# A change to a kernel

A Trainium2 kernel in raw Bass. Each change is traced through the code before it is run; then its result is given, and at the end why.

## The inputs

From the reference program:

~~~python
kernel_name = 'mk_audio_tower_d1_tok_aud1d512_r4_2ed2b3'
~~~

The reference program's inputs, by name, type and shape:

~~~text
x: float32 [64, 5000]
L0_tok_weight: float32 [16, 5000, 128]
L0_tok_bias: float32 [16, 128]
L0_tok_mask: float32 [5000, 128]
L0_attn_W_dq: float32 [128, 64]
L0_attn_W_uq: float32 [64, 128]
L0_attn_W_qr: float32 [64, 16]
L0_attn_W_dkv: float32 [128, 85]
L0_attn_W_ukv: float32 [85, 256]
L0_attn_W_kr: float32 [128, 16]
L0_attn_W_o: float32 [128, 128]
L0_attn_q_ln_g: float32 [64]
L0_attn_q_ln_b: float32 [64]
L0_attn_kv_ln_g: float32 [85]
L0_attn_kv_ln_b: float32 [85]
L0_ffn_gate_w: float32 [64, 128]
L0_ffn_w1: float32 [64, 128, 64]
L0_ffn_w3: float32 [64, 128, 64]
L0_ffn_w2: float32 [64, 64, 128]
L0_ffn_sw1: float32 [128, 128]
L0_ffn_sw3: float32 [128, 128]
L0_ffn_sw2: float32 [128, 128]
~~~

## The kernel

This version passes the check below. Parts that the changes do not touch are left out, as marked.

~~~python
import math
from contextlib import ExitStack
from itertools import islice
import numpy as np
import concourse.bass as bass
from concourse import mybir
ALU = mybir.AluOpType
ACT = mybir.ActivationFunctionType
AX = mybir.AxisListType
F32 = mybir.dt.float32
BF16 = mybir.dt.bfloat16
U32 = mybir.dt.uint32
I32 = mybir.dt.int32
P = 128
B, S, G, D = 64, 16, 5000, 128
NCH = 2 * B * (S // 2) // P
GC = G // P
GREM = G - GC * P
UC = GC // 3
UNITS = 6
RING = 2 * UNITS
NH, DH, R = 8, 16, 2
DK = DH + R
QP, KVP, RD = D // 2, 2 * D // 3, D // 8
E, H = 64, 64
SLOTS, SLOTS2 = 64, 32
NCH1 = 6
ROWS = (E * SLOTS, E * SLOTS2)
PAIRS = E // 2
PG = 4
GROUPS1, GROUPS = ROWS[0] // (PG * P), sum(ROWS) // (PG * P)
EARLY = 3
ROUTE_SCALE = 2.5
CAP = 256
LEAD = 3
POOL_MORE = 3
HALVES = ((0, 7), (7, 13))
QUARTERS = ((0, 4), (4, 7), (7, 10), (10, 13))
EPS = 1e-5
NEG = -3.0e38
SCALE = 1.0 / math.sqrt(DK)
FAR = 100000.0
C_ID, C_IOTA, C_COS, C_SIN, C_W = 0, 128, 192, 208, 224
M_BEFORE, M_UPTO, M_SAME, M_W = 0, P, 2 * P, 3 * P
def EXPERTS(g):
    slots = SLOTS if g < GROUPS1 else SLOTS2
    count = PG * P // slots
    return (g if g < GROUPS1 else g - GROUPS1) * count, count, slots
def T_BANK(g):
    return 0 if g < GROUPS1 else (0, 2)[g % 2]
def U_BANK(g):
    return (1, 5)[g % 2]
def Y_BANK(g):
    return 7 if g < GROUPS1 else (7, 6)[g % 2]
def shape_constants():
    c = np.zeros((P, C_W), np.float32)
    c[:, C_ID:C_ID + P] = np.eye(P)
    c[:, C_IOTA:C_IOTA + E] = np.arange(E)
    c[:, C_COS:C_COS + S] = np.cos(np.arange(S))
    c[:, C_SIN:C_SIN + S] = np.sin(np.arange(S))
    return c
def order_masks():
    half, batch = np.arange(P) // B, np.arange(P) % B
    m = np.zeros((P, M_W), np.float32)
    m[:, M_BEFORE:M_BEFORE + P] = batch[:, None] < batch[None, :]
    m[:, M_UPTO:M_UPTO + P] = batch[:, None] <= batch[None, :]
    m[:, M_SAME:M_SAME + P] = batch[:, None] * 2 + half[:, None] < batch[None, :] * 2 + half[None, :]
    return m
def tower_kernel(nc, x, tok_w, tok_b, tok_mask, W_dq, W_uq, W_qr, W_dkv, W_ukv, W_kr, W_o,
                 q_ln_g, q_ln_b, kv_ln_g, kv_ln_b, gate_w, w1, w3, w2, sw1, sw3, sw2, consts, masks, out):
    with ExitStack() as ctx:
        def sb(name, shape, dt=F32):
            return ctx.enter_context(nc.sbuf_tensor(name, shape, dt))
        def sem(name):
            return ctx.enter_context(nc.semaphore(name))
        xs_dram, ys_dram = ([nc.dram_tensor(f"expert_{name}_{r + 1}", (ROWS[r], D), F32, kind="Internal").ap()
                             for r in range(2)] for name in ("inputs", "outputs"))
        bank = [ctx.enter_context(nc.psum_tensor(f"bank{i}", [P, 512], F32)) for i in range(8)]
        ring = sb("ring", [P, RING * UC * D])
        mask = sb("mask", [P, GC * D])
        w13 = sb("w13", [P, E, 2, H])
        w2p = sb("w2p", [P, PAIRS, D])
        xT = sb("xT", [P, GC * B])
        xrem = sb("xrem", [P, B])
        cst = sb("cst", [P, C_W])
# ... lines 86 to 96 left out
        half = sb("half", [P, 2])
# ... lines 98 to 121 left out
        flag_i = sb("flag_i", [P, 1], I32)
        msum = sb("msum", [P, NCH, E], BF16)
        rank = sb("rank", [P, 2])
        slot = sb("slot", [P, NCH, 2])
        far = sb("far", [P, 2])
        s_idx = sb("scatter_index", [P, NCH, 2], U32)
        g_idx = sb("gather_index", [P, NCH, 2], U32)
        wrem = w2p[0:GREM + 1, 0:S, :]
        def ring_view(a, n):
            return ring[:, a:a + n]
        xs = ring_view(0, sum(ROWS) * D // P).rearrange("p (i d) -> p i d", d=D)
        ys = ring_view(6144, sum(ROWS) * D // P).rearrange("p (i d) -> p i d", d=D)
        yg = ring_view(12288, 2 * NCH * D).rearrange("p (i d) -> p i d", d=D)
        zeros = ring_view(12288, E * SLOTS2 * D // P)
        xsT = [ring_view(14336 + 512 * i, 512) for i in range(2)]
        hT = [ring_view(15360 + 256 * i, 256) for i in range(2)]
        sil = [ring_view(15872 + 256 * i, 256) for i in range(2)]
        gt = [ring_view(16384 + 256 * i, 256) for i in range(2)]
        sw13 = ring_view(16896, 2 * D).rearrange("p (a d) -> p a d", a=2)
        sw2s = ring_view(17152, D)
        fin = ring_view(17280, NCH * D).rearrange("p (j d) -> p j d", d=D)
        ssil, shs = ring_view(18304, 512), ring_view(18816, 512)
        xst = w13[0:B].rearrange("p e a h -> p (e a h)")[:, 0:G]
        wo, gw, mrem = hres[:, NCH - 1, :], hres[:, NCH - 2, :], hres[:, NCH - 3, :]
        xn = qkn[:, 0:D]
        rjunk = prod[:, 0:2 * E].rearrange("p (k e) -> p k e", k=2)
        m_in = ring_view(0, M_W)
        m_bf = ring_view(512, M_W // 2).bitcast(BF16)
        sel_bf = ring_view(1024, NCH * E // 2).bitcast(BF16).rearrange("p (j e) -> p j e", e=E)
        pick = ring_view(1536, E)
        gates = ring_view(2048, NCH * E).rearrange("p (j e) -> p j e", e=E)
        f_sil = ring_view(3072, 2 * H).rearrange("p (a h) -> p a h", h=H)
        f_mid = ring_view(3328, 2 * H)
        f_midT = ring_view(3584, P)
        ident = cst[:, C_ID:C_ID + P]
        iota = cst[:, C_IOTA:C_IOTA + E]
        s_x, s_cst, s_rem, s_mrem = sem("x_in"), sem("cst_in"), sem("rem_in"), sem("mrem_in")
        s_pw, s_qw, s_tw, s_sw = sem("proj_w_in"), sem("qkv_w_in"), sem("turned_w_in"), sem("shared_w_in")
# ... lines 160 to 167 left out
        s_masked, s_pmask, s_remm, s_tok = sem("piece_masked"), sem("unit_masked_pool"), sem("rem_masked"), sem("third_summed")
        s_hres = sem("h_kept")
        s_var_h, s_var_qk, s_var_h2 = sem("variance_h"), sem("variance_qk"), sem("variance_h2")
        s_rstd_h, s_rstd_qk, s_rstd_h2 = sem("rstd_h"), sem("rstd_qk"), sem("rstd_h2")
        s_xn, s_xnT, s_xnTs, s_proj = sem("xn"), sem("xn_transposed"), sem("xnT_copied"), sem("projected")
        s_qkn, s_qkT, s_qkTs, s_qkv, s_kv = (sem("qk_normed"), sem("qk_transposed"), sem("qkT_copied"), sem("qkv"),
                                             sem("qkv_copied"))
        s_sc, s_p, s_o, s_oT, s_oTs, s_att = (sem("scores"), sem("probs"), sem("heads"), sem("o_transposed"),
                                              sem("oT_copied"), sem("attended"))
        s_xf, s_xfT, s_xfTs, s_gate = sem("xf"), sem("xf_transposed"), sem("xfT_copied"), sem("gate_logits")
        s_sel, s_count, s_rank, s_slot, s_scat = (sem("selected"), sem("counted_before"), sem("ranked"), sem("slots"),
                                                  [sem("scattered_1"), sem("scattered_2")])
        s_top, s_exp, s_gidx = sem("top2"), sem("top2_exp"), sem("gather_slots")
        s_sh1, s_ssil, s_shs, s_sh2, s_shared = (sem("shared_up"), sem("shared_silu"), sem("shared_mid"),
                                                 sem("shared_down"), sem("shared_added"))
        s_t1, s_xsT, s_m1, s_sil, s_hT, s_m2, s_ys = (
            sem("xs_transposed"), sem("xsT_copied"), sem("up"), sem("silu"), sem("mid"), sem("down"), sem("y_copied"))
        s_yout = [sem("y_out_1"), sem("y_out_2")]
        s_yg = [sem(f"y_gathered{j}") for j in range(NCH)]
        s_fin, s_out = sem("final"), sem("out")
        s_total, s_flag = sem("expert_totals"), sem("flag")
        s_fm, s_fsel, s_fpos, s_fgate = sem("order_masks_in"), sem("full_selected"), sem("full_positions"), sem("full_gates")
        s_f1, s_fsil, s_fmid, s_ft, s_fT, s_f2, s_facc = (sem("full_up"), sem("full_silu"), sem("full_mid"),
            sem("full_transposed"), sem("full_midT"), sem("full_down"), sem("full_added"))
        s_fg = sem("full_product")
        s_dve, s_pool = sem("vector_chain"), sem("gpsimd_chain")
        tw = tok_w[:, 0:GC * P, :].rearrange("e (p c) n -> e p (c n)", c=GC)
        tm = tok_mask[0:GC * P, :].rearrange("(p c) n -> p (c n)", c=GC)
        def pool_units(j):
            return (2, 4) if POOL_MORE <= j < NCH - 1 else (4,)
        def halves(units):
            return [(q, a, b) for t in range(3) for a, b in HALVES for q in (2 * t, 2 * t + 1) if q in units]
        def vector_pieces(j):
            return halves([q for q in range(UNITS) if q not in pool_units(j)])
        def pool_pieces(j):
            return halves(pool_units(j))
        def masked_until(pieces, j, last):
            return sum(len(pieces(i)) for i in range(j)) + pieces(j).index(last) + 1
        def unit(j, q, a=0, b=UC):
            r = (j % 2) * UNITS + q
            return ring[:, (r * UC + a) * D:(r * UC + b) * D]
        block = ctx.enter_context(nc.Block())
        @block.sync
        def _(sp):
            for j in range(NCH):
                for q in range(UNITS):
# ... lines 214 to 217 left out
                    if j >= 2:
                        sp.wait_ge(s_tok, 3 * (j - 2) + t + 1)
                    sp.dma_start(unit(j, q), tw[2 * j + par, :, t * UC * D:(t + 1) * UC * D]).then_inc(
                        s_ring[(j % 2) * UNITS + q], 16)
                    if j == 0 and q == 0:
# ... lines 223 to 227 left out
            sp.wait_ge(s_xTp, 5)
            sp.dma_start(w13[:, :, 0, :], w1.rearrange("e d h -> d e h")).then_inc(s_w13, 16)
            sp.dma_start(w13[:, :, 1, :], w3.rearrange("e d h -> d e h")).then_inc(s_w13, 16)
            sp.wait_ge(s_tok, 3 * NCH)
            sp.dma_start(sw13[:, 0, :], sw1).then_inc(s_sw, 16)
            sp.dma_start(sw13[:, 1, :], sw3).then_inc(s_sw, 16)
            sp.dma_start(sw2s, sw2).then_inc(s_sw, 16)
            for par in range(2):
                sp.dma_start(w2p[64 * par:64 * par + 64], w2[par::2].rearrange("i h d -> h i d")).then_inc(s_w2, 16)
            sp.wait_ge(s_zsrc, 2)
            sp.dma_start(xs_dram[1].rearrange("(p r) d -> p (r d)", p=P), zeros).then_inc(s_zero[1], 16)
            for r in range(2):
                groups = range(GROUPS1) if r == 0 else range(GROUPS1, GROUPS)
                sp.wait_ge(s_scat[r], 16 * 2 * (NCH1 if r == 0 else NCH - NCH1))
                for i in groups[::2]:
                    sp.dma_start(xs[:, PG * i:PG * (i + 2), :],
                                 xs_dram[r][512 * (i - groups[0]):512 * (i + 2 - groups[0]), :].rearrange("(i p) d -> p i d", p=P)).then_inc(s_xs[i // 2], 16)
                for g in groups:
                    sp.wait_ge(s_ys, g + 1)
                    sp.dma_start(ys_dram[r][512 * (g - groups[0]):512 * (g + 1 - groups[0]), :].rearrange("(i p) d -> p i d", p=P),
                                 ys[:, PG * g:PG * g + PG, :]).then_inc(s_yout[r], 16)
            def write_out():
                for i in range(NCH // 2):
                    sp.wait_ge(s_fin, 2 * i + 2)
                    for par in range(2):
                        sp.dma_start(out[:, 4 * i + par:4 * i + 4:2, :],
                                     fin[64 * par:64 * par + 64, 2 * i:2 * i + 2, :]).then_inc(s_out, 16)
            write_out()
            sp.wait_ge(s_out, 16 * NCH)
            full = sp.value_load(flag_i[0:1, 0:1], min_val=0, max_val=1)
            with sp.If(full == 1):
                sp.wait_ge(s_yout[0], 16 * GROUPS1)
                sp.dma_start(m_in, masks).then_inc(s_fm, 16)
                sp.wait_ge(s_facc, 1 + NCH * PAIRS)
                for par in range(2):
                    sp.dma_start(out[:, par::2, :], fin[64 * par:64 * par + 64]).then_inc(s_out, 16)
                sp.wait_ge(s_out, 16 * (NCH + 2))
        @block.gpsimd
        def _(pool):
            pool.memset(prod[:, 0:2048], 0.0).then_inc(s_zsrc, 1)
            pool.memset(half[:], -0.5).then_inc(s_pool, 1)
            pool.wait_ge(s_ones, 1)
            pool.affine_select(out=ltri[:], in_=ones[:], pattern=[[1, P]], compare_op=ALU.is_ge, fill=0.0,
                               base=-1, channel_multiplier=-1).then_inc(s_ltri, 1)
            pool.wait_ge(s_pool, 1)
            def root(s_var, n, a, b, s_rstd):
                pool.wait_ge(s_var, n)
                pool.tensor_tensor(rstd[:, a:b], mv[:, a:b, 1], half[:, 0:b - a], ALU.pow).then_inc(s_rstd, 1)
            def mask_piece(j, n):
                if j >= NCH or n >= len(pool_pieces(j)):
                    return
                q, a, b = pool_pieces(j)[n]
                pool.wait_ge(s_ring[(j % 2) * UNITS + q], 16 * (j // 2 + 1))
                if j == 0:
                    pool.wait_ge(s_mask[q // 2], 16)
                m = (q // 2) * UC
                pool.tensor_tensor(unit(j, q, a, b), unit(j, q, a, b), mask[:, (m + a) * D:(m + b) * D],
                                   ALU.mult).then_inc(s_pmask, 1)
            def root_h(j):
                root(s_var_h, j + 1, 0, 1, s_rstd_h)
            def root_qk(j):
                root(s_var_qk, j + 1, 1, 3, s_rstd_qk)
            def root_h2(j):
                root(s_var_h2, j + 1, 3, 4, s_rstd_h2)
            def scatter(j):
                if j == 0:
                    pool.wait_ge(s_zero[0], 32)
                if j == NCH1:
                    pool.wait_ge(s_zero[1], 16)
                pool.wait_ge(s_slot, j + 1)
                for k in range(2):
                    pool.indirect_dma_start(
                        out=xs_dram[j // NCH1], out_offset=bass.IndirectOffsetOnAxis(ap=s_idx[:, j, k:k + 1], axis=0),
                        in_=xf[:, j, :], in_offset=None, bounds_check=ROWS[j // NCH1] - 1, oob_is_err=False).then_inc(s_scat[j // NCH1], 16)
            for c in range(NCH):
                b, d = c - 2, c - 3
                mask_piece(c, 0)
                if d >= 0:
                    root_h2(d)
                if b >= 0:
                    root_qk(b)
                mask_piece(c, 1)
                mask_piece(c, 2)
                if d >= 0:
                    scatter(d)
                mask_piece(c, 3)
                if c >= 1:
                    root_h(c - 1)
            def mid(g):
                pool.wait_ge(s_sil, g + 1)
                if g >= 2:
                    pool.wait_ge(s_m2, g - 1)
                pool.tensor_tensor(hT[g % 2], sil[g % 2], gt[g % 2], ALU.mult).then_inc(s_hT, 1)
            root_h2(NCH - 3)
            root_qk(NCH - 2)
            root_h(NCH - 1)
            scatter(NCH - 3)
            pool.wait_ge(s_tok, 3 * NCH)
            pool.memset(zeros, 0.0).then_inc(s_zsrc, 1)
            root_qk(NCH - 1)
            root_h2(NCH - 2)
            scatter(NCH - 2)
            for g in range(0, EARLY):
                mid(g)
            root_h2(NCH - 1)
            scatter(NCH - 1)
            for g in range(EARLY, GROUPS1):
                mid(g)
            for r in range(2):
                pool.wait_ge(s_gidx, r + 1)
                pool.wait_ge(s_yout[r], 16 * (GROUPS1 if r == 0 else GROUPS - GROUPS1))
                for j in range(NCH1) if r == 0 else range(NCH1, NCH):
                    for k in range(2):
                        pool.indirect_dma_start(
                            out=yg[:, 2 * j + k, :], out_offset=None, in_=ys_dram[r],
# ... lines 343 to 345 left out
        def _(act):
            act.dma_start(cst[:], consts).then_inc(s_cst, 16)
            act.dma_start(wproj[:, 0:QP], W_dq).then_inc(s_pw, 16)
            act.dma_start(wproj[:, QP:QP + KVP], W_dkv).then_inc(s_pw, 16)
# ... lines 350 to 361 left out
            for i in range(5):
                act.wait_ge(s_xTp, i + 1)
                w = min(8, GC - 8 * i) * B
                act.copy(xT[:, 512 * i:512 * i + w], bank[i][:, 0:w]).then_inc(s_xTs, 1)
            act.wait_ge(s_onesx, 1)
            act.copy(xrem[0:GREM, :], bank[4][0:GREM, 448:512]).then_inc(s_xTs, 1)
            def keep_h(j):
                act.wait_ge(s_tok, 3 * j + 3)
                act.copy(hres[:, j, :], bank[j % 2][:, 0:D]).then_inc(s_hres, 1)
            def copy_xnT(j):
                act.wait_ge(s_xnT, j + 1)
                act.copy(xnT[:], bank[2][:, 0:P]).then_inc(s_xnTs, 1)
            def copy_qkv(j):
                act.wait_ge(s_qkT, j + 1)
                act.activation(cqT[0:QP, :], bank[2][0:QP, 0:P], ACT.Identity, bias=lnp[0:QP, 1:2], scale=lnp[0:QP, 0:1])
                act.activation(ckvT[0:KVP, :], bank[2][0:KVP, P:2 * P], ACT.Identity,
                               bias=lnp[0:KVP, 3:4], scale=lnp[0:KVP, 2:3]).then_inc(s_qkTs, 1)
                act.wait_ge(s_qkv, j + 1)
                act.copy(kcat[:, 2 * j:2 * j + 2, :, DH:DK].rearrange("p a h r -> p a r h"),
# ... lines 381 to 388 left out
            def probs(j):
                n = 2 * j + 2
                act.wait_ge(s_sc, j + 1)
                act.activation(sc[:, 0, 0:n * NH], sc[:, 1, 0:n * NH], ACT.Exp, scale=SCALE).then_inc(s_p, 1)
            def copy_oT(j):
                act.wait_ge(s_oT, j + 1)
                act.copy(oT[:], bank[6][:, 0:P]).then_inc(s_oTs, 1)
            def copy_xfT(j):
                act.wait_ge(s_xfT, j + 1)
                act.copy(xfT[:, P * j:P * j + P], bank[6][:, 256:384]).then_inc(s_xfTs, 1)
            act.wait_ge(s_qw, 16 * 6)
            for c in range(NCH):
                a, b, d = c - 1, c - 2, c - 3
                if c == 1:
                    act.wait_ge(s_wTp, 1)
                    act.copy(woT[:], bank[7][:, 0:D]).then_inc(s_wT, 1)
                    act.copy(gwT[:], bank[7][:, D:D + E]).then_inc(s_wT, 1)
                if d >= 0:
                    copy_oT(d)
# ... lines 408 to 410 left out
                    copy_xfT(d)
                if b >= 0:
                    copy_qkv(b)
                if a >= 0:
                    keep_h(a)
                if b >= 0:
                    probs(b)
            def copy_xsT(g):
                act.wait_ge(s_t1, g + 1)
                if g >= 2:
                    act.wait_ge(s_m1, g - 1)
                act.copy(xsT[g % 2], bank[T_BANK(g)][:]).then_inc(s_xsT, 1)
            def silu(g):
                act.wait_ge(s_m1, g + 1)
                if g >= 2:
                    act.wait_ge(s_hT, g - 1)
                if g < GROUPS1:
                    act.copy(gt[g % 2], bank[U_BANK(g)][:, 256:512])
                act.activation(sil[g % 2], bank[U_BANK(g)][:, 0:256], ACT.Silu).then_inc(s_sil, 1)
            def copy_y(g):
                act.wait_ge(s_m2, g + 1)
                act.copy(ys[:, PG * g:PG * g + PG, :], bank[Y_BANK(g)][:].rearrange("p (i d) -> p i d", d=D)).then_inc(s_ys, 1)
            def expert_groups(first, last, end):
                for g in range(first, last):
                    if g in (0, GROUPS1):
                        copy_xsT(g)
                    if g + 1 < end:
                        copy_xsT(g + 1)
                    silu(g)
                    if g not in (0, GROUPS1):
                        copy_y(g - 1)
                if last == end:
                    copy_y(end - 1)
            keep_h(NCH - 1)
            copy_oT(NCH - 3)
            copy_xnT(NCH - 2)
            copy_xfT(NCH - 3)
            copy_qkv(NCH - 2)
            copy_xnT(NCH - 1)
            probs(NCH - 2)
            copy_oT(NCH - 2)
            copy_qkv(NCH - 1)
            copy_xfT(NCH - 2)
            probs(NCH - 1)
            expert_groups(0, EARLY, GROUPS1)
            copy_oT(NCH - 1)
            copy_xfT(NCH - 1)
            act.wait_ge(s_top, NCH)
            act.activation(ew[:, 0], top[:, :, 0:2], ACT.Exp, scale=-1.0).then_inc(s_exp, 1)
            expert_groups(EARLY, GROUPS1, GROUPS1)
            for i in range(2):
                act.wait_ge(s_sh1, i + 1)
                if i == 1:
                    act.wait_ge(s_shs, 1)
                act.activation(ssil, bank[2][:], ACT.Silu).then_inc(s_ssil, 1)
            expert_groups(GROUPS1, GROUPS, GROUPS)
            act.wait_ge(s_flag, 1)
            full = act.value_load(flag_i[0:1, 0:1], min_val=0, max_val=1)
            with act.If(full == 1):
                with act.Fori(0, PAIRS) as i:
                    for j in range(NCH):
                        act.wait_ge(s_f1, i * NCH + (j + 1))
                        act.activation(f_sil, bank[0][:, 0:4 * H].rearrange("p (a f) -> p a f", a=2)[:, :, 0:H],
                                       ACT.Silu).then_inc(s_fsil, 1)
                        act.wait_ge(s_ft, i * NCH + (j + 1))
                        act.copy(f_midT, bank[1][:, 0:P]).then_inc(s_fT, 1)
        @block.tensor
        def _(pe):
            pe.wait_ge(s_cst, 16)
            pe.wait_ge(s_x, 16)
            for c in range(GC):
                last = pe.transpose(bank[c // 8][:, (c % 8) * B:(c % 8 + 1) * B], xst[:, c:GC * P:GC], ident[0:B, 0:B])
                if c % 8 == 7:
                    last.then_inc(s_xTp, 1)
            pe.transpose(bank[4][0:GREM, 448:512], xst[:, GC * P:G], ident[0:B, 0:B]).then_inc(s_xTp, 1)
            pe.wait_ge(s_xTs, 6)
            def sum_genes(j, n):
# ... lines 488 to 491 left out
                for q in (2 * t, 2 * t + 1):
                    s_done, pieces = (s_pmask, pool_pieces) if q in pool_units(j) else (s_masked, vector_pieces)
                    pe.wait_ge(s_done, masked_until(pieces, j, (q, *half)))
                if t == 0 and a == 0 and j >= 2:
                    pe.wait_ge(s_hres, j - 1)
# ... lines 497 to 509 left out
            def turn_xn(j):
                pe.wait_ge(s_xn, j + 1)
                pe.transpose(bank[2][:, 0:P], xn, ident).then_inc(s_xnT, 1)
            def project(j):
                pe.wait_ge(s_xnTs, j + 1)
                if j >= 1:
                    pe.wait_ge(s_kv, 2 * j)
                pe.matmul(bank[3][:, 0:QP + KVP], xnT[:], wproj[:], start=True, stop=True).then_inc(s_proj, 1)
            def turn_qk(j):
                pe.wait_ge(s_qkn, j + 1)
                pe.transpose(bank[2][0:QP, 0:P], qkn[:, 0:QP], ident)
                pe.transpose(bank[2][0:KVP, P:2 * P], qkn[:, QP:], ident).then_inc(s_qkT, 1)
# ... lines 522 to 537 left out
            def turn_o(j):
                pe.wait_ge(s_o, j + 1)
                if j >= 1:
                    pe.wait_ge(s_slot, j)
                pe.transpose(bank[6][:, 0:P], o[:, 1, :], ident).then_inc(s_oT, 1)
            def attend(j):
                pe.wait_ge(s_oTs, j + 1)
                pe.matmul(bank[6][:, P:P + D], oT[:], woT[:], start=True, stop=True).then_inc(s_att, 1)
            def turn_xf(j):
                pe.wait_ge(s_xf, j + 1)
                pe.transpose(bank[6][:, 256:384], xf[:, j, :], ident).then_inc(s_xfT, 1)
            def gate(j):
                pe.wait_ge(s_xfTs, j + 1)
                pe.matmul(bank[6][:, 384:384 + E], xfT[:, P * j:P * j + P], gwT[:], start=True, stop=True).then_inc(s_gate, 1)
            def rank_tokens(j):
                pe.wait_ge(s_sel, j + 1)
                pe.wait_ge(s_top, j + 1)
                last = pe.matmul(bank[6][:, 448:448 + E], ltri[:], msel[:], start=True, stop=(j in (0, NCH1)))
                if j not in (0, NCH1):
                    pe.wait_ge(s_count, j)
                    last = pe.matmul(bank[6][:, 448:448 + E], ones[:], msum[:, j - 1, :], start=False, stop=True)
                last.then_inc(s_rank, 1)
            for c in range(NCH):
                b, d = c - 2, c - 3
                if c == 1:
                    pe.wait_ge(s_tw, 32)
                    pe.transpose(bank[7][:, 0:D], wo, ident)
                    pe.transpose(bank[7][:, D:D + E], gw[0:E, :], ident[0:E, 0:E]).then_inc(s_wTp, 1)
                    pe.wait_ge(s_wT, 2)
                    pe.wait_ge(s_ltri, 1)
# ... lines 568 to 583 left out
                    turn_xf(d)
                if project_b:
                    turn_qk(b)
                sum_genes(c, 4)
                if attend_d:
                    gate(d)
                if project_b:
                    qkv(b)
                if attend_d:
                    rank_tokens(d)
                for n in range(5, 12):
                    sum_genes(c, n)
            def turn_xs(g):
                if g % 2 == 0:
                    pe.wait_ge(s_xs[g // 2], 16)
                if g >= 1:
                    pe.wait_ge(s_xsT, g if g <= GROUPS1 else g - 1)
                for i in range(PG):
                    last = pe.transpose(bank[T_BANK(g)][:, i * P:(i + 1) * P], xs[:, PG * g + i, :], ident)
                last.then_inc(s_t1, 1)
            def up(g):
                first, count, slots = EXPERTS(g)
                pe.wait_ge(s_xsT, g + 1)
                if g == 0:
                    pe.wait_ge(s_w13, 32)
                if g >= 2:
                    pe.wait_ge(s_hT, g - 1)
                for l in range(count):
                    par, col = l % 2, l // 2 * slots
                    for a in range(2):
                        last = pe.matmul(bank[U_BANK(g)][64 * par:64 * par + 64, 256 * a + col:256 * a + col + slots],
                                         w13[:, first + l, a, :], xsT[g % 2][:, l * slots:(l + 1) * slots],
                                         start=True, stop=True)
                last.then_inc(s_m1, 1)
            def down(g):
                first, count, slots = EXPERTS(g)
                pe.wait_ge(s_hT, g + 1)
                if g == 0:
                    pe.wait_ge(s_w2, 32)
                if g >= 1:
                    pe.wait_ge(s_ys, g if g <= GROUPS1 else g - 1)
                for l in range(count):
                    par, col, row, tile = l % 2, l // 2 * slots, l * slots % P, l * slots // P
                    last = pe.matmul(bank[Y_BANK(g)][row:row + slots, tile * D:(tile + 1) * D],
                                     hT[g % 2][64 * par:64 * par + 64, col:col + slots],
                                     w2p[64 * par:64 * par + 64, (first + l) // 2, :], start=True, stop=True)
                last.then_inc(s_m2, 1)
            def expert_groups(first, last, end):
                for g in range(first, last):
                    if g in (0, GROUPS1):
                        turn_xs(g)
                    up(g)
                    if g + 1 < end:
                        turn_xs(g + 1)
                    if g not in (0, GROUPS1):
                        down(g - 1)
                if last == end:
                    down(end - 1)
            j, k, l = NCH - 3, NCH - 2, NCH - 1
            turn_o(j)
            turn_xn(k)
            attend(j)
            project(k)
            turn_xf(j)
            turn_qk(k)
            gate(j)
            qkv(k)
            rank_tokens(j)
            turn_xn(l)
            project(l)
            turn_o(k)
            turn_qk(l)
# ... lines 656 to 669 left out
            pe.matmul(bank[6][:, 0:E], ones[:], msum[:, NCH1 - 1, :], start=True, stop=True)
            pe.matmul(bank[6][:, E:2 * E], ones[:], msum[:, NCH - 1, :], start=True, stop=True).then_inc(s_total, 1)
            pe.wait_ge(s_sw, 48)
            for i in range(2):
                if i == 1:
                    pe.wait_ge(s_shs, 1)
                for a in range(2):
                    last = pe.matmul(bank[2 + a][:], sw13[:, a, :], xfT[:, 512 * i:512 * i + 512], start=True, stop=True)
                last.then_inc(s_sh1, 1)
                pe.wait_ge(s_shs, i + 1)
                if i == 1:
                    pe.wait_ge(s_shared, 1)
                for c in range(4):
                    last = pe.matmul(bank[4][:, c * D:(c + 1) * D], shs[:, c * P:(c + 1) * P], sw2s, start=True, stop=True)
# ... lines 684 to 687 left out
            with pe.If(full == 1):
                pe.wait_ge(s_fsel, NCH)
                pe.wait_ge(s_ys, GROUPS)
                for j in range(NCH):
                    if j >= 1:
# ... lines 693 to 697 left out
                with pe.Fori(0, PAIRS) as i:
                    for j in range(NCH):
                        pe.wait_ge(s_facc, i * NCH + (j + 1))
                        pe.matmul(bank[0][:, 0:4 * H], xfT[:, P * j:P * j + P],
                                  w13[:].rearrange("p e a h -> p (e a h)")[:, bass.ds(i * (4 * H), 4 * H)],
                                  start=True, stop=True).then_inc(s_f1, 1)
                        pe.wait_ge(s_fmid, i * NCH + (j + 1))
                        pe.transpose(bank[1][:, 0:P], f_mid, ident).then_inc(s_ft, 1)
# ... lines 706 to 709 left out
        def _(dve):
            chain = [0]
            def mark(ins):
                chain[0] += 1
                ins.then_inc(s_dve, 1)
            def marked():
                dve.wait_ge(s_dve, chain[0])
            def then(ins):
                mark(ins)
                marked()
# ... lines 720 to 741 left out
            def mask_pieces(n):
                for j, q, a, b in islice(pieces, n):
                    dve.wait_ge(s_ring[(j % 2) * UNITS + q], 16 * (j // 2 + 1))
                    if j == 0 and q % 2 == 0:
                        dve.wait_ge(s_mask[q // 2], 16)
                    m = (q // 2) * UC
                    dve.tensor_tensor(unit(j, q, a, b), unit(j, q, a, b), mask[:, (m + a) * D:(m + b) * D],
                                      ALU.mult).then_inc(s_masked, 1)
            def aggregate(a, b, s_var):
                for i in range(a, b):
                    mark(dve.bn_aggr(mv[:, i, :], stats[:, i, :]))
                marked()
                dve.tensor_scalar(mv[:, a:b, 1], mv[:, a:b, 1], EPS, None, ALU.add).then_inc(s_var, 1)
            def norm(out, v, i):
                return dve.tensor_scalar(out, v, mv[:, i, 0:1], rstd[:, i:i + 1], ALU.subtract, ALU.mult)
            def scores(j):
                n, f = 2 * j + 2, NH * DK
                dve.wait_ge(s_kv, 2 * j + 1)
                if j == 0:
                    dve.wait_ge(s_zero[0], 32)
                pr = prod[:, 0:n * f].rearrange("p (s f) -> p s f", f=f)
                then(dve.tensor_tensor(pr, kcat[:, 0:n].rearrange("p s h d -> p s (h d)"),
                                       qcat[:].rearrange("p (a h) d -> p a (h d)", a=1).to_broadcast([P, n, f]), ALU.mult))
                then(dve.tensor_reduce(sc[:, 0, 0:n * NH], prod[:, 0:n * f].rearrange("p (s d) -> p s d", d=DK), AX.X, ALU.add))
                then(dve.memset(sc[0:64, 0, (n - 1) * NH:n * NH], NEG))
            def less_max(j):
                n = 2 * j + 2
                sv = sc[:, 0, 0:n * NH].rearrange("p (s h) -> p s h", h=NH)
                then(dve.tensor_reduce(mx[:, 0, :], sv.rearrange("p s h -> p h s"), AX.X, ALU.max))
                dve.tensor_tensor(sc[:, 1, 0:n * NH].rearrange("p (s h) -> p s h", h=NH), sv,
                                  mx[:, 0:1, :].to_broadcast([P, n, NH]), ALU.subtract).then_inc(s_sc, 1)
# ... lines 773 to 785 left out
            def stats_h(j):
                dve.wait_ge(s_hres, j + 1)
                then(dve.bn_stats(stats[:, 0, :], hres[:, j, :]))
                aggregate(0, 1, s_var_h)
            def norm_h(j):
                dve.wait_ge(s_rstd_h, j + 1)
                if j >= 1:
                    dve.wait_ge(s_qkT, j)
                norm(xn, hres[:, j, :], 0).then_inc(s_xn, 1)
            def stats_qk(j):
                dve.wait_ge(s_proj, j + 1)
                mark(dve.bn_stats(stats[:, 1, :], bank[3][:, 0:QP]))
                mark(dve.bn_stats(stats[:, 2, :], bank[3][:, QP:QP + KVP]))
                marked()
                aggregate(1, 3, s_var_qk)
            def norm_qk(j):
                dve.wait_ge(s_rstd_qk, j + 1)
                norm(qkn[:, 0:QP], bank[3][:, 0:QP], 1)
                norm(qkn[:, QP:], bank[3][:, QP:QP + KVP], 2).then_inc(s_qkn, 1)
            def add_attended(j):
                dve.wait_ge(s_att, j + 1)
                then(dve.tensor_tensor(hres[:, j, :], hres[:, j, :], bank[6][:, P:P + D], ALU.add))
                then(dve.bn_stats(stats[:, 3, :], hres[:, j, :]))
                aggregate(3, 4, s_var_h2)
            def norm_xf(j):
                dve.wait_ge(s_rstd_h2, j + 1)
                norm(xf[:, j, :], hres[:, j, :], 3).then_inc(s_xf, 1)
# ... lines 813 to 825 left out
            def place(j):
                dve.wait_ge(s_rank, j + 1)
                dve.wait_ge(s_top, j + 1)
                for k in range(2):
                    mark(dve.scalar_tensor_tensor(rjunk[:, k], iota, topi[:, j, k:k + 1], bank[6][:, 448:448 + E],
                                                  ALU.is_equal, ALU.mult, accum_out=rank[:, k:k + 1]))
                marked()
                slots = float(SLOTS if j < NCH1 else SLOTS2)
                mark(dve.scalar_tensor_tensor(slot[:, j, :], topi[:, j, 0:2], slots, rank[:], ALU.mult, ALU.add))
                mark(dve.tensor_scalar(far[:], rank[:], slots, FAR, ALU.is_ge, ALU.mult))
                marked()
                dve.tensor_tensor(s_idx[:, j, :], slot[:, j, :], far[:], ALU.add).then_inc(s_slot, 1)
            def gather_slots(r, first, last):
                dve.tensor_scalar(g_idx[:, first:last], slot[:, first:last], float(ROWS[r] - 1), None, ALU.min).then_inc(s_gidx, 1)
            mask_pieces(LEAD)
            for c in range(NCH):
# ... lines 842 to 872 left out
                if c == 0:
                    dve.wait_ge(s_rem, 32)
                    dve.wait_ge(s_mrem, 16)
                    dve.tensor_tensor(wrem[0:GREM], wrem[0:GREM],
                                      mrem[0:GREM, :].rearrange("p (a n) -> p a n", a=1).to_broadcast([GREM, S, D]),
                                      ALU.mult).then_inc(s_remm, 1)
            j, k, l = NCH - 3, NCH - 2, NCH - 1
            add_attended(j)
# ... lines 881 to 912 left out
            marked()
            dve.wait_ge(s_total, 1)
            for r in range(2):
                mark(dve.tensor_reduce(flag[:, r:r + 1], bank[6][:, E * r:E * r + E], AX.X, ALU.max))
            marked()
            then(dve.scalar_tensor_tensor(flag[:, 0:1], flag[:, 1:2], float(SLOTS // SLOTS2), flag[:, 0:1], ALU.mult, ALU.max))
            dve.tensor_scalar(flag_i[:], flag[:, 0:1], float(SLOTS), None, ALU.is_gt).then_inc(s_flag, 1)
            for i in range(2):
                dve.wait_ge(s_ssil, i + 1)
                if i == 1:
                    dve.wait_ge(s_sh2, 1)
                dve.tensor_tensor(shs, ssil, bank[3][:], ALU.mult).then_inc(s_shs, 1)
                dve.wait_ge(s_sh2, i + 1)
                hv = hres[:, 4 * i:4 * i + 4, :].rearrange("p j d -> p (j d)")
                dve.tensor_tensor(hv, hv, bank[4][:], ALU.add).then_inc(s_shared, 1)
            def mid(g):
                dve.wait_ge(s_sil, g + 1)
                dve.wait_ge(s_m2, g - 1)
                dve.tensor_tensor(hT[g % 2], sil[g % 2], bank[U_BANK(g)][:, 256:512], ALU.mult).then_inc(s_hT, 1)
            def combine(j):
                dve.wait_ge(s_yg[j], 32)
                if j == 0:
                    dve.wait_ge(s_shared, 2)
                then(dve.scalar_tensor_tensor(fin[:, j, :], yg[:, 2 * j, :], wts[:, j, 0:1], hres[:, j, :], ALU.mult, ALU.add))
                dve.scalar_tensor_tensor(fin[:, j, :], yg[:, 2 * j + 1, :], wts[:, j, 1:2], fin[:, j, :],
                                         ALU.mult, ALU.add).then_inc(s_fin, 1)
            for g in range(GROUPS1, GROUPS):
                mid(g)
            for j in range(NCH):
                combine(j)
            full = dve.value_load(flag_i[0:1, 0:1], min_val=0, max_val=1)
            with dve.If(full == 1):
                dve.wait_ge(s_fm, 16)
                mark(dve.tensor_copy(m_bf, m_in))
                for j in range(NCH):
                    then(dve.tensor_scalar(pick, iota, topi[:, j, 0:1], None, ALU.is_equal))
                    dve.scalar_tensor_tensor(sel_bf[:, j, :], iota, topi[:, j, 1:2], pick, ALU.is_equal, ALU.add).then_inc(s_fsel, 1)
                    dve.wait_ge(s_fsel, j + 1)
                for j in range(NCH):
                    if j >= 1:
                        dve.wait_ge(s_fgate, j)
                    then(dve.scalar_tensor_tensor(pick, iota, topi[:, j, 0:1], wts[:, j, 0:1].to_broadcast([P, E]),
                                                  ALU.is_equal, ALU.mult))
# ... lines 956 to 959 left out
                    dve.wait_ge(s_fpos, j + 1)
                    dve.scalar_tensor_tensor(gates[:, j, :], bank[6][:, 0:E], float(CAP), pick, ALU.is_lt, ALU.mult).then_inc(s_fgate, 1)
                dve.wait_ge(s_out, 16 * NCH)
                dve.wait_ge(s_fgate, NCH)
                dve.tensor_copy(fin[:], hres[:]).then_inc(s_facc, 1)
                with dve.Fori(0, PAIRS) as i:
                    for j in range(NCH):
                        dve.wait_ge(s_fsil, i * NCH + (j + 1))
                        dve.tensor_tensor(f_mid.rearrange("p (a h) -> p a h", h=H), f_sil,
                                          bank[0][:, 0:4 * H].rearrange("p (a f) -> p a f", a=2)[:, :, H:2 * H],
                                          ALU.mult).then_inc(s_fg, 1)
                        dve.wait_ge(s_fg, i * NCH + (j + 1))
                        gj = gates[:, j, bass.ds(i * 2, 2)].rearrange("p (a b) -> p a b", b=1)
                        dve.tensor_tensor(f_mid.rearrange("p (a h) -> p a h", h=H), f_mid.rearrange("p (a h) -> p a h", h=H),
                                          gj.to_broadcast([P, 2, H]), ALU.mult).then_inc(s_fmid, 1)
                        dve.wait_ge(s_f2, i * NCH + (j + 1))
                        dve.tensor_tensor(fin[:, j, :], fin[:, j, :], bank[2][:, 0:D], ALU.add).then_inc(s_facc, 1)
_INS = ['x', 'L0_tok_weight', 'L0_tok_bias', 'L0_tok_mask', 'L0_attn_W_dq', 'L0_attn_W_uq', 'L0_attn_W_qr', 'L0_attn_W_dkv',
        'L0_attn_W_ukv', 'L0_attn_W_kr', 'L0_attn_W_o', 'L0_attn_q_ln_g', 'L0_attn_q_ln_b', 'L0_attn_kv_ln_g',
        'L0_attn_kv_ln_b', 'L0_ffn_gate_w', 'L0_ffn_w1', 'L0_ffn_w3', 'L0_ffn_w2', 'L0_ffn_sw1', 'L0_ffn_sw3', 'L0_ffn_sw2']
_OUTS = [((B, S, D), 'float32')]
def kernel(**inputs):
# ... lines 982 to 987 left out
    for name in _INS:
        a = _np.ascontiguousarray(inputs[name])
        arrays[f"in_{name}_dram"] = a
        args.append(nc.dram_tensor(f"in_{name}_dram", a.shape, _mybir.dt.from_np(a.dtype), kind="ExternalInput").ap())
    for name, c in (("consts_dram", shape_constants()), ("masks_dram", order_masks())):
        arrays[name] = c
        args.append(nc.dram_tensor(name, c.shape, _mybir.dt.from_np(c.dtype), kind="ExternalInput").ap())
    for i, (shape, dtype) in enumerate(_OUTS):
        dt = _mybir.dt.from_np(_np.dtype(dtype))
        args.append(nc.dram_tensor(f"out_{i}_dram", shape, dt, kind="ExternalOutput").ap())
# ... lines 998 to 1002 left out
~~~

## The check

Each version is built for the chip and then run in the instruction-level simulator with its race detector on. The run must end, and the outputs must be finite and agree with the reference within bounds. A version can fail by a data race, a semaphore race, a deadlock, NaN or inf, wrong values, a read of memory that it has not written, or a refusal by the build. The simulator fills memory that was never written with NaN and refuses most reads of bytes that still belong to an earlier tile. The race detector takes semaphore waits and drains, with what follows from them, as order. Queue order serves between TensorE's matmuls and transposes, except in the row-tile case below; on another engine it does not order a compute instruction's write after an earlier compute instruction's read, whatever the distance. It also counts as data races, when nothing orders them, two engines on one PSUM bank and 32-partition quadrant, reads included; two matmuls from different row tiles of one tiling mode into one bank and quadrant; and two Pool instructions in which different Q7 cores both read or both write the same 16 partitions, the cores being counted from each operand's start partition. A wait on an engine's compute instruction covers its earlier compute instructions. Most reads of SBUF or PSUM bytes last written under another tensor's name are refused, padding included.

## Change 1, to the kernel above

~~~diff
--- before.py
+++ after.py
@@ -47,9 +47,11 @@
     count = PG * P // slots
     return (g if g < GROUPS1 else g - GROUPS1) * count, count, slots
 def T_BANK(g):
-    return 0 if g < GROUPS1 else (0, 2)[g % 2]
+    return (0, 2)[g % 2]
 def U_BANK(g):
     return (1, 5)[g % 2]
+def M_BANK(g):
+    return (3, 4)[g % 2]
 def Y_BANK(g):
     return 7 if g < GROUPS1 else (7, 6)[g % 2]
 def shape_constants():
@@ -134,13 +136,14 @@
         yg = ring_view(12288, 2 * NCH * D).rearrange("p (i d) -> p i d", d=D)
         zeros = ring_view(12288, E * SLOTS2 * D // P)
         xsT = [ring_view(14336 + 512 * i, 512) for i in range(2)]
-        hT = [ring_view(15360 + 256 * i, 256) for i in range(2)]
-        sil = [ring_view(15872 + 256 * i, 256) for i in range(2)]
-        gt = [ring_view(16384 + 256 * i, 256) for i in range(2)]
+        hT = [ring_view(15360 + 512 * i, 512) for i in range(2)]
+        sil = [ring_view(16384 + 256 * i, 256).rearrange("p (i h) -> p i h", h=H) for i in range(2)]
         sw13 = ring_view(16896, 2 * D).rearrange("p (a d) -> p a d", a=2)
         sw2s = ring_view(17152, D)
         fin = ring_view(17280, NCH * D).rearrange("p (j d) -> p j d", d=D)
         ssil, shs = ring_view(18304, 512), ring_view(18816, 512)
+        hm = [mask[:, 512 * i:512 * i + 512].rearrange("p (i d) -> p i d", d=D) for i in range(4)]
+        gt = [mask[:, 2048 + 256 * i:2304 + 256 * i].rearrange("p (i h) -> p i h", h=H) for i in range(2)]
         xst = w13[0:B].rearrange("p e a h -> p (e a h)")[:, 0:G]
         wo, gw, mrem = hres[:, NCH - 1, :], hres[:, NCH - 2, :], hres[:, NCH - 3, :]
         xn = qkn[:, 0:D]
@@ -180,8 +183,10 @@
         s_top, s_exp, s_gidx = sem("top2"), sem("top2_exp"), sem("gather_slots")
         s_sh1, s_ssil, s_shs, s_sh2, s_shared = (sem("shared_up"), sem("shared_silu"), sem("shared_mid"),
                                                  sem("shared_down"), sem("shared_added"))
-        s_t1, s_xsT, s_m1, s_sil, s_hT, s_m2, s_ys = (
-            sem("xs_transposed"), sem("xsT_copied"), sem("up"), sem("silu"), sem("mid"), sem("down"), sem("y_copied"))
+        s_t1, s_xsT, s_m1, s_sil, s_hm, s_t2, s_hT, s_m2, s_ys = (
+            sem("xs_transposed"), sem("xsT_copied"), sem("up"), sem("silu"), sem("mid"), sem("mid_transposed"),
+            sem("midT_copied"), sem("down"), sem("y_copied"))
+        s_hmz = sem("mid_zeroed")
         s_yout = [sem("y_out_1"), sem("y_out_2")]
         s_yg = [sem(f"y_gathered{j}") for j in range(NCH)]
         s_fin, s_out = sem("final"), sem("out")
@@ -316,14 +321,20 @@
             def mid(g):
                 pool.wait_ge(s_sil, g + 1)
                 if g >= 2:
-                    pool.wait_ge(s_m2, g - 1)
-                pool.tensor_tensor(hT[g % 2], sil[g % 2], gt[g % 2], ALU.mult).then_inc(s_hT, 1)
+                    pool.wait_ge(s_t2, g - 1)
+                for r in range(2):
+                    rows = slice(64 * r, 64 * r + 64)
+                    last = pool.tensor_tensor(hm[g % 2][rows, :, 64 * r:64 * r + 64], sil[g % 2][rows], gt[g % 2][rows], ALU.mult)
+                last.then_inc(s_hm, 1)
             root_h2(NCH - 3)
             root_qk(NCH - 2)
             root_h(NCH - 1)
             scatter(NCH - 3)
             pool.wait_ge(s_tok, 3 * NCH)
             pool.memset(zeros, 0.0).then_inc(s_zsrc, 1)
+            for i in range(4):
+                pool.memset(hm[i], 0.0).then_inc(s_hmz, 1)
+            pool.wait_ge(s_hmz, 4)
             root_qk(NCH - 1)
             root_h2(NCH - 2)
             scatter(NCH - 2)
@@ -423,22 +434,29 @@
             def silu(g):
                 act.wait_ge(s_m1, g + 1)
                 if g >= 2:
-                    act.wait_ge(s_hT, g - 1)
+                    act.wait_ge(s_hm, g - 1)
+                both = bank[U_BANK(g)][:].rearrange("p (i f) -> p i f", f=2 * H)
                 if g < GROUPS1:
-                    act.copy(gt[g % 2], bank[U_BANK(g)][:, 256:512])
-                act.activation(sil[g % 2], bank[U_BANK(g)][:, 0:256], ACT.Silu).then_inc(s_sil, 1)
+                    act.copy(gt[g % 2], both[:, :, H:2 * H])
+                act.activation(sil[g % 2], both[:, :, 0:H], ACT.Silu).then_inc(s_sil, 1)
+            def copy_midT(g):
+                act.wait_ge(s_t2, g + 1)
+                if g >= 2:
+                    act.wait_ge(s_m2, g - 1)
+                act.copy(hT[g % 2], bank[M_BANK(g)][:]).then_inc(s_hT, 1)
             def copy_y(g):
                 act.wait_ge(s_m2, g + 1)
                 act.copy(ys[:, PG * g:PG * g + PG, :], bank[Y_BANK(g)][:].rearrange("p (i d) -> p i d", d=D)).then_inc(s_ys, 1)
             def expert_groups(first, last, end):
                 for g in range(first, last):
-                    if g in (0, GROUPS1):
+                    if g == 0:
                         copy_xsT(g)
-                    if g + 1 < end:
+                    if g + 1 < end and end == GROUPS1:
                         copy_xsT(g + 1)
                     silu(g)
                     if g not in (0, GROUPS1):
                         copy_y(g - 1)
+                    copy_midT(g)
                 if last == end:
                     copy_y(end - 1)
             keep_h(NCH - 1)
@@ -596,8 +614,10 @@
             def turn_xs(g):
                 if g % 2 == 0:
                     pe.wait_ge(s_xs[g // 2], 16)
-                if g >= 1:
-                    pe.wait_ge(s_xsT, g if g <= GROUPS1 else g - 1)
+                if g >= 2:
+                    pe.wait_ge(s_xsT, g - 1)
+                if g == GROUPS1 + 1:
+                    pe.wait_ge(s_shs, 2)
                 for i in range(PG):
                     last = pe.transpose(bank[T_BANK(g)][:, i * P:(i + 1) * P], xs[:, PG * g + i, :], ident)
                 last.then_inc(s_t1, 1)
@@ -607,14 +627,22 @@
                 if g == 0:
                     pe.wait_ge(s_w13, 32)
                 if g >= 2:
+                    pe.wait_ge(s_hm, g - 1)
+                for l in range(count):
+                    row, tile = l * slots % P, l * slots // P
+                    last = pe.matmul(bank[U_BANK(g)][row:row + slots, tile * P:(tile + 1) * P],
+                                     xsT[g % 2][:, l * slots:(l + 1) * slots],
+                                     w13[:, first + l].rearrange("p a h -> p (a h)"), start=True, stop=True)
+                last.then_inc(s_m1, 1)
+            def turn_mid(g):
+                pe.wait_ge(s_hm, g + 1)
+                if g >= 2:
                     pe.wait_ge(s_hT, g - 1)
-                for l in range(count):
-                    par, col = l % 2, l // 2 * slots
-                    for a in range(2):
-                        last = pe.matmul(bank[U_BANK(g)][64 * par:64 * par + 64, 256 * a + col:256 * a + col + slots],
-                                         w13[:, first + l, a, :], xsT[g % 2][:, l * slots:(l + 1) * slots],
-                                         start=True, stop=True)
-                last.then_inc(s_m1, 1)
+                if g == GROUPS1 + 1:
+                    pe.wait_ge(s_shared, 2)
+                for i in range(PG):
+                    last = pe.transpose(bank[M_BANK(g)][:, i * P:(i + 1) * P], hm[g // GROUPS1 * 2 + g % 2][:, i, :], ident)
+                last.then_inc(s_t2, 1)
             def down(g):
                 first, count, slots = EXPERTS(g)
                 pe.wait_ge(s_hT, g + 1)
@@ -622,21 +650,23 @@
                     pe.wait_ge(s_w2, 32)
                 if g >= 1:
                     pe.wait_ge(s_ys, g if g <= GROUPS1 else g - 1)
-                for l in range(count):
-                    par, col, row, tile = l % 2, l // 2 * slots, l * slots % P, l * slots // P
-                    last = pe.matmul(bank[Y_BANK(g)][row:row + slots, tile * D:(tile + 1) * D],
-                                     hT[g % 2][64 * par:64 * par + 64, col:col + slots],
-                                     w2p[64 * par:64 * par + 64, (first + l) // 2, :], start=True, stop=True)
+                for n in range(count // 2):
+                    row, tile = 2 * n * slots % P, 2 * n * slots // P
+                    last = pe.matmul(bank[Y_BANK(g)][row:row + 2 * slots, tile * D:(tile + 1) * D],
+                                     hT[g % 2][:, 2 * n * slots:2 * (n + 1) * slots], w2p[:, first // 2 + n, :],
+                                     start=True, stop=True)
                 last.then_inc(s_m2, 1)
             def expert_groups(first, last, end):
                 for g in range(first, last):
                     if g in (0, GROUPS1):
                         turn_xs(g)
+                        turn_xs(g + 1)
                     up(g)
-                    if g + 1 < end:
-                        turn_xs(g + 1)
                     if g not in (0, GROUPS1):
                         down(g - 1)
+                    turn_mid(g)
+                    if g + 2 < end:
+                        turn_xs(g + 2)
                 if last == end:
                     down(end - 1)
             j, k, l = NCH - 3, NCH - 2, NCH - 1
@@ -925,10 +955,18 @@
                 dve.wait_ge(s_sh2, i + 1)
                 hv = hres[:, 4 * i:4 * i + 4, :].rearrange("p j d -> p (j d)")
                 dve.tensor_tensor(hv, hv, bank[4][:], ALU.add).then_inc(s_shared, 1)
+            def copy_xsT(g):
+                dve.wait_ge(s_t1, g + 1)
+                dve.wait_ge(s_m1, g - 1)
+                dve.tensor_copy(xsT[g % 2], bank[T_BANK(g)][:]).then_inc(s_xsT, 1)
             def mid(g):
                 dve.wait_ge(s_sil, g + 1)
-                dve.wait_ge(s_m2, g - 1)
-                dve.tensor_tensor(hT[g % 2], sil[g % 2], bank[U_BANK(g)][:, 256:512], ALU.mult).then_inc(s_hT, 1)
+                dve.wait_ge(s_t2, g - 1)
+                for r in range(4):
+                    rows, half = slice(SLOTS2 * r, SLOTS2 * (r + 1)), r % 2 * H
+                    last = dve.tensor_tensor(hm[2 + g % 2][rows, :, half:half + H], sil[g % 2][rows],
+                                             bank[U_BANK(g)][rows].rearrange("p (i f) -> p i f", f=2 * H)[:, :, H:2 * H], ALU.mult)
+                last.then_inc(s_hm, 1)
             def combine(j):
                 dve.wait_ge(s_yg[j], 32)
                 if j == 0:
@@ -936,7 +974,11 @@
                 then(dve.scalar_tensor_tensor(fin[:, j, :], yg[:, 2 * j, :], wts[:, j, 0:1], hres[:, j, :], ALU.mult, ALU.add))
                 dve.scalar_tensor_tensor(fin[:, j, :], yg[:, 2 * j + 1, :], wts[:, j, 1:2], fin[:, j, :],
                                          ALU.mult, ALU.add).then_inc(s_fin, 1)
+            dve.wait_ge(s_hmz, 4)
+            copy_xsT(GROUPS1)
             for g in range(GROUPS1, GROUPS):
+                if g + 1 < GROUPS:
+                    copy_xsT(g + 1)
                 mid(g)
             for j in range(NCH):
                 combine(j)
~~~

### Trace

1. Hunks in order.
- T_BANK becomes (0,2) for all groups. M_BANK (3,4) is new.
- hT grows to 2x512 and sil moves. hm (4x512) and gt (2x256) now live in `mask`.
- Semaphores s_hm, s_t2 and s_hmz are added.
- Pool mid writes hm in two halves of 64 rows. Pool also zeroes hm four times and waits for it.
- ACT silu reads with a stride and copy_midT fills hT. In the second phase ACT no longer copies xsT.
- PE: turn_xs runs two groups ahead, `up` puts slots on partitions, turn_mid is new, and `down` takes pairs with K=128.
- DVE: copy_xsT for groups 8..11, and mid in four row blocks.

2. Sizes. GROUPS1=8, GROUPS=12, NCH=8. For g<8, count=8 and slots=64; after that, 16 and 32. In the ring, xsT is 14336..15360, hT 15360..16384, sil 16384..16896, and sw13 starts at 16896, so nothing overlaps. `mask` has 39*128=4992 columns and hm plus gt use 2560. No SBUF tensor is added.

3. Is the arithmetic still the same?
- g<8: expert l=2i+r writes `[row:row+slots, tile*P:...]` at row 64r, tile i, with w1 in columns 0..63 and w3 in 64..127. silu takes `0:H`, gt takes `H:2*H`. Pool puts the product of rows 64r.. into columns 64r.. of hm. Transposed, hT holds h at partitions 64r+h, column 128i+64r+s, and zero in the other half.
- `down` n=i multiplies by `w2p[:, first//2+n]`, whose half r is w2 of expert first+2i+r, so the sum is right. The output has row 0 and tile n.
- g>=8: l=4i+r at row 32r, half=(r%2)*H. `down` n=3 gives row 64, tile 1, hT columns 192..255, which are experts 6 and 7 with w2p entry first//2+3. This matches too.

4. Are hm's zero halves really there? `pool.memset(hm[i], 0.0)` covers all 128 rows and 512 columns of each. Pool waits `s_hmz, 4` before mid, and so does DVE. Group products overwrite only the same diagonal blocks each time. hm index `g // GROUPS1 * 2 + g % 2` gives 0,1 then 2,3, as the writers use.

5. Do these writes race with the reads of mask? The memset follows `pool.wait_ge(s_tok, 3 * NCH)`. PE's sums wait s_masked and s_pmask for each piece, so both engines' last mask reads precede it. ACT's first gt write follows keep_h(7), which waits s_tok 24.

6. Pool cores. Row block r=1 starts at partition 64, so cores 0-3 serve partitions 64..127, which cores 4-7 serve in a full instruction. Is there an unordered full neighbour?
- Memsets: ordered by the s_hmz wait.
- root_qk(7) and root_h2(6) before mid(0): mid(0) waits s_sil 1. ACT issues that after copy_qkv(7) and copy_xfT(6), whose waits lead through PE and the DVE norms to those roots' increments.
- root_h2(7) after mid(2): it waits s_var_h2 8, from add_attended(7), from s_att 8, from ACT copy_oT(7). ACT reaches that only after copy_midT(2), which waits s_t2 3, and turn_mid(2) waits s_hm 3. So mid(2) is finished.
- mid(3) waits s_sil 4, after copy_xfT(7), which follows s_rstd_h2 8.
- The two blocks of one mid touch different partitions; r=1 blocks of different groups use the same cores. Every full-width neighbour is ordered.

7. Bank 2 in the first phase. turn_xs(1) now has no s_xsT wait. Its last earlier reader is ACT copy_qkv(7). ACT must pass `s_qkv, j + 1` with j=7 before it makes s_xsT 1, which up(0) needs. Since turn_xs(1) and up(0) are in one expert_groups call, qkv(7) must be issued before that call. qkv is partly left out. It consumes cqT and ckvT, so a passing version orders it after s_qkTs 8, the end of the bank 2 reads.

8. Banks 3 and 4 in the first phase. turn_mid(0) waits s_hm 1, hence s_sil 1, which ACT makes after copy_qkv(7) and probs(7). probs(7) waits s_sc 8, which covers all DVE work before the scores, including norm_qk and rope. heads is left out; no printed line has it read banks 3 or 4.

9. Shared experts. Bank 2's last reader is copy_xsT(7), which up(7) waited for through s_xsT 8. Bank 3's is copy_midT(6), waited by down(6) as s_hT 7. Bank 4's is copy_midT(7), waited by down(7) as s_hT 8. On the way back, turn_xs(9) waits s_shs 2, covering ACT's read of bank 2 and DVE's of bank 3; turn_mid(8) follows it. turn_mid(9), bank 4, waits s_shared 2.

10. Reuse inside the pipeline, g=4. turn_xs(4) waits s_xsT 3 (bank 0 copied for g=2). copy_xsT(4) waits s_m1 3. up(4) waits s_hm 3, so bank 1 and gt are consumed. Pool mid(4) waits s_t2 3. turn_mid(4) waits s_hT 3. copy_midT(4) waits s_m2 3. silu(4) waits s_hm 3. Each count names group 2's consumer.

11. Do two engines on one semaphore race? s_xsT passes from ACT to DVE: copy_xsT(8) waits s_t1 9, and PE had passed s_xsT 8 in up(7). s_hm passes from Pool to DVE: mid(8) waits s_sil 9, after up(8), after turn_mid(7) passed s_hm 8. Both handovers are ordered. Only ACT now increments s_hT.

12. Deadlock, first phase, g=1. PE: up1, down0 (s_hT 1), turn_mid1, turn_xs3 (s_xsT 2). ACT: copy_xsT2 (needs turn_xs2, issued after turn_mid0), silu1, copy_y0, copy_midT1. Pool mid1 needs only s_sil 2. It advances. With EARLY=3, PE stops after turn_xs(4), whose s_xs[2] load needs only scatters 0..5; down(2) and copy_y(2) both fall in the next call.

13. Second phase. DVE: c8, c9, mid8, c10, mid9, c11, mid10, mid11. PE: t8, t9, up8, tm8, t10, up9, down8, tm9, t11, up10, down9, tm10, up11, down10, tm11, down11. c10 needs t10, issued after tm8, which needs mid8, which precedes c10. c11 needs t11, after tm9, after mid9. ACT: silu8, midT8, silu9, y8, midT9, then on alike; y8 needs down8, issued before tm9. At the end, down11 needs s_hT 12 and s_ys 10, both already reachable. No cycle.

14. Operands. DVE mid starts at partitions 0, 32, 64, 96 with 32 rows and has one PSUM and one SBUF input. Pool touches only SBUF. PE outputs start at 0/32/64/96, at most 128 columns each, all K=128, so there is a single row tile. The conditional path uses banks 0, 1, 2 after up(11) and turn_mid(10), which waited for their last readers, and bank 6 after `pe.wait_ge(s_ys, GROUPS)`.

15. Weighing. No fault was found. The riskiest new access is Pool's r=1 block beside full-width roots, closed by copy_midT(2)'s `act.wait_ge(s_t2, g + 1)` before copy_oT(7), and by ACT's copy_xfT waits. Next is turn_xs(1) in bank 2, which depends partly on unseen qkv lines. The forecast is that the version passes.

Verdict before the run: it passes the check (chance of passing: 85 in 100).

### Result

The version failed with a data race.

~~~text
RaceCondition: Serialization hazard (Pool instruction with Q7 core 4 reading SBUF partitions 64-79 then Pool instruction with Q7 core 0 reading SBUF partitions 64-79): the earlier instruction completes at semaphore $177 >= 32 and engine Pool has only waited for $177 >= 0 when the current instruction issues; two Q7 cores both reading, or both writing, the same 16 SBUF partitions at the same time can corrupt data and hang the Pool engine (seen on trn2 hardware). Make the Pool engine wait for the earlier instruction's completion before it issues the current one.
Earlier instruction:
I-377 :  PL DMACopy out=[dt.float32@expert_inputs_2_set:[[128, 2048], [1, 128]]] in=[dt.float32@xf_set+768:[[1024, 128], [1, 128]], dt.uint32@scatter_index_set+13:[[16, 128], [1, 1]], R[Pool_val_2047_375]] queue=qPoolDynamic mode=Copy oob_is_err=False cce_op=AluOpType.bypass single_packet=False ant_dge_precooked=False  update:S[scattered_2]+=16
Current instruction:
I-380 :  PL TensorTensor out=[dt.float32@mask_set+319552:[[4992, 64], [128, 4], [1, 64]]] in=[dt.float32@ring_set+1294336:[[19968, 64], [1, 256]], dt.float32@mask_set+321536:[[4992, 64], [1, 256]]] op=AluOpType.mult  update:S[mid]++1
~~~

## Trying a fix

The message pairs two Pool instructions. I-377 reads `xf_set+768` and `scatter_index_set+13`, so it is `scatter(6)` with k=1. I-380 writes `mask_set+319552`, which is 64 rows of 4992 plus 64: the r=1 block of `mid(0)`. That block starts at partition 64, so core 0 reads partitions 64-79 there, which core 4 reads in the scatter. Each scatter adds 32 to `scattered_2`, but Pool goes on to `mid(0)` having waited for 0. The slice `rows` with r=1 in the new `mid` set it off; step 6 weighed the roots and memsets, not the scatters. `scatter(7)` before `mid(3)` has the same slip. A repair can supply completion, 32 and then 64, before each mid; the end of `scatter` serves both and keeps the diagonal blocks.

~~~diff
--- before.py
+++ after.py
@@ -305,4 +305,6 @@
                         out=xs_dram[j // NCH1], out_offset=bass.IndirectOffsetOnAxis(ap=s_idx[:, j, k:k + 1], axis=0),
                         in_=xf[:, j, :], in_offset=None, bounds_check=ROWS[j // NCH1] - 1, oob_is_err=False).then_inc(s_scat[j // NCH1], 16)
+                if j >= NCH1:
+                    pool.wait_ge(s_scat[1], 32 * (j + 1 - NCH1))
             for c in range(NCH):
                 b, d = c - 2, c - 3
~~~

Counts 32 and 64 cover both DMAs of `scatter(6)` and `scatter(7)` before the next mid. Neither wait can deadlock: the DMAs are already issued and need nothing later. Scatters 0 to 5 reach `mid(0)` through SP's wait for 192, `s_xs` and `s_sil`; the gathers follow `s_yout`. The remaining risk is a second fault hidden so far, in the strided PSUM reads or the reused banks, or a root whose chain crosses left-out lines. Chance of passing: 82 in 100.

The patched version passed the check.

The run confirms that the waits at the end of `scatter` remove the hazard; the patched version was not run on a chip. The patch cures the fault, for `scatter(7)` and `mid(3)` too, though no run tested that pair alone. It gives up the overlap of these DMAs with the following mids. One wording is false: "Each scatter adds 32 to `scattered_2`". Scatters 0 to 5 add to `scattered_1`, by `s_scat[j // NCH1]`.

## Why change 1 failed

Consecutive Pool instructions are no barrier between cores: the stated check counts the hazard, and the Trainium skill's GPSIMD Engine Reference says that one Pool instruction's completion does not hold back the next. Before the change every operand of `mid` covered all partitions from 0, so each core kept its own.

The hazard of two cores on the same 16 partitions is real on trn2. That core 4 reads partitions 64-79 for the scatter rests on the message alone, which does not say which operand the cores read.

The trace in hindsight. Step 6 went wrong. It asked "Is there an unordered full neighbour?", listed the memsets and the roots, and closed with "Every full-width neighbour is ordered." The scatters were never listed, although `scatter(NCH - 2)` stands directly before `for g in range(0, EARLY)` and `scatter(NCH - 1)` directly before `mid(3)`. They were left out as if an indirect DMA were not a Pool instruction with per-partition operands.

In the failing version the only printed wait on `s_scat[1]` is in the sync block, after the first phase's `s_ys` waits. The chain to `s_sil` 1 covers `s_scat[0]` through `s_xs[0]`, so scatters 0 to 5 are ordered; scatters 6 and 7 are not ordered before the mids that follow them.

Step 15 picked the right access, the r=1 block, but closed it against the roots only.

To carry over. When the start partition of a Pool operand changes, look for every other Pool instruction, indirect DMAs included, such that different cores in the two both read, or both write, the same 16 partitions. Check that Pool reaches, between the two, an explicit drain or a wait that follows from the earlier one's completion, directly or through other engines. The two blocks of one `mid` start at different partitions but share none, so they need no such wait.
